# A change to a kernel

A Trainium2 kernel in raw Bass. Each change is traced through the code before it is run; then its result is given, and at the end why.

## The inputs

From the reference program:

~~~python
kernel_name = 'mk_adaln_ffn_d1_seqx_r4_2280d0'
~~~

The reference program's inputs, by name, type and shape:

~~~text
x: float32 [64, 64, 512]
cond_2048: float32 [64, 512]
L0_cond_coupling: float32 [512, 512]
L0_cond_bias: float32 [512]
L0_ffn_gate_w: float32 [8, 512]
L0_ffn_gate_bias: float32 [8]
L0_ffn_shared_gw: float32 [1408, 512]
L0_ffn_shared_dw: float32 [512, 704]
L0_ffn_up_w: float32 [8, 704, 512]
L0_ffn_down_w: float32 [8, 512, 352]
~~~

## The kernel

This version passes the check below. Parts that the changes do not touch are left out, as marked.

~~~python
from contextlib import ExitStack
import numpy as np
import concourse.bass as bass
from concourse import mybir
F32 = mybir.dt.float32
F16 = mybir.dt.float16
I32 = mybir.dt.int32
ACT = mybir.ActivationFunctionType
ALU = mybir.AluOpType
AXIS = mybir.AxisListType
P = 128
B, T, N = 64, 64, 512
NC = N // P
E = 8
H = 352
TOKENS = B * T
TILES = TOKENS // P
STEPS = P // B
STAGES = 4
GS = STEPS * STAGES
UP = NC * 2 * H
HK = [(k, min(P, H - k)) for k in range(0, H, P)]
WC = UP + len(HK) * N
DT, EPS, ALPHA, BETA, CLAMP = 0.01, 0.08, 0.7, 0.8, 20.0
STEP = [DT / 2, DT / 2, DT, DT / 6]
SW = 2.0 ** 8
SX = 2.0 ** 11
ST = 2.0 ** 15
SH = 2.0 ** 4
ROW = N + 1 + E
IOW = 16 * -(-ROW // 16)
REGION = TOKENS + P
NO_ROWS = E * REGION
TAGS = 4
SLOTS = (TOKENS * 2 + E * (P - 1)) // P + 1
GROUPS = (2,) * 16
FIRST_OF = [sum(GROUPS[:g]) for g in range(len(GROUPS) + 1)]
GM = max(GROUPS)
assert FIRST_OF[-1] == TILES
def full_tiles(tiles):
    return -(-(2 * P * tiles - E * (P - 1)) // P)
def group_of(tile):
    return sum(first <= tile for first in FIRST_OF[1:])
def listed_groups(n):
    return sum(first < n - 1 for first in FIRST_OF[1:])
FIRST = NC + 1
PIECES = [(2 * H, P)] * NC + [(N, hn) for _, hn in HK]
PIECE_AT = [2 * sum(cols for cols, _ in PIECES[:n]) for n in range(len(PIECES))]
W16 = 2 * WC
AHEAD = 3 * 4 * H
PER = len(PIECES)
NP = (E + 2) * PER
BY_POOL = [n % PER >= (NC if n < 2 * PER else PER // 2) for n in range(NP)]
HI_AT = {1: [0], 2: [1], 3: [2], 4: [3], 5: [4, 5], 6: [6], 7: [7, 8], 8: [9, 10], 9: [11], 10: [12], 11: [13]}
for n in range(2 * PER, NP):
    HI_AT.setdefault(12 + (n - 2 * PER) * 50 // (NP - 2 * PER), []).append(n)
LO_AT = {g + 1: at for g, at in HI_AT.items()}
LOAD_AT = {}
# ... lines 59 to 62 left out
XFIRST_TILE = max(LO_AT) // GS + 1
ROUTE_FIRST = [((), (), (), (), ()),
# ... lines 65 to 71 left out
ROUTE_SECOND = [((), (), (), (25,), (26,)),
# ... lines 73 to 79 left out
ROUTE_LAST = [((), (), (), (), ()),
# ... lines 81 to 87 left out
NROUTE, ENTER = 44, 33
def route_of(tile):
    if tile == TILES:
        return len(GROUPS) - 1, ROUTE_LAST
    if tile in FIRST_OF[1:]:
        return group_of(tile - 1), ROUTE_FIRST
    if tile - 1 in FIRST_OF[1:]:
        return group_of(tile - 2), ROUTE_SECOND
    return None
# ... lines 97 to 101 left out
XTILE = X_AT.index(2)
assert all(X_AT[XTILE:])
XFIRST = X0[TILES + 1]
JOBS0 = [0, 0]
JOB_OF = []
for n in range(1, TILES + 1):
    JOB_OF += [JOBS0[n] + 2 + x for x in range(X_AT[n])]
    JOBS0.append(JOBS0[n] + 2 + X_AT[n])
JOB_OF += [JOBS0[TILES + 1] + x for x in range(SLOTS - XFIRST)]
class Pos:
    def __init__(self, tile, jobs=None, xjobs=None):
        self.tile = tile
        self.jobs0 = JOBS0[tile] if jobs is None else jobs
        self.x0 = X0[tile] if xjobs is None else xjobs
    def tiles(self, per, off=0, local=0):
        return per * (self.tile + off) + local
    def jobs(self, j):
        return self.jobs0 + j
    def xjobs(self, x, per=1, local=0):
        return per * (self.x0 + x) + local
ENDING = Pos(TILES)
def tail_pos(it):
    return Pos(TILES + 1, JOBS0[TILES + 1] + 2 * it, XFIRST + 2 * it)
NTAIL = (SLOTS - XFIRST) // 2
assert SLOTS % 2 == 0
def build(nc, drive, cond, rows, coupling, bias, gate, gate_bias, up, down, out, xs):
    with ExitStack() as ctx:
        def sb(name, shape, dt=F32):
            return ctx.enter_context(nc.sbuf_tensor(name, shape, dt))
        def pb(name, shape, dt=F32):
            return ctx.enter_context(nc.psum_tensor(name, shape, dt))
# ... lines 133 to 145 left out
        th = sb("th", [P, 2, NC, B], F16)
        drv = [sb(f"drv{i}", [P, NC, B]) for i in range(STEPS)]
        qp = sb("qp", [P, 2, NC, P], F16)
        hid = sb("hid", [P, H])
        ht = sb("ht", [P, 2, len(HK), P], F16)
        io = sb("io", [P, 2, GM, IOW])
        res = sb("res", [P, N])
# ... lines 153 to 171 left out
        idx = sb("idx", [P, 2, 2, GM], I32)
        fill_idx = r["o1"][:, 0:E].bitcast(I32)
        todo = sb("todo", [1, 2 * SLOTS], I32)
        tok = [sb(f"tok{i}", [P, 1], I32) for i in range(TAGS)]
        ws = [cols[:, 6 + i:7 + i] for i in range(TAGS)]
        ps_rk = pb("ps_rk", [P, NC, B])
        ps_g = pb("ps_g", [P, 512])
        ps_u = pb("ps_u", [P, 512])
        ps_t = pb("ps_t", [P, len(HK), P])
        ps_y = pb("ps_y", [P, N])
        ps_l = pb("ps_l", [P, 512])
        ps_n = pb("ps_n", [P, 512])
        tanh_bank = pb("tanh", [P, 2, NC, B])
        tanh, cube = tanh_bank[:, 0], tanh_bank[:, 1]
        RANK, TOTAL, LIST = 0, GM * E, GM * E + E
        names = ("blank cond_in consts_in consts set_up zeroed bias_rdy "
# ... lines 188 to 190 left out
                 "tanh_rdy th_rdy tl_rdy sq_rdy rk_mm cubic_rdy base_rdy next_raw q_rdy "
                 "v_rdy w_rdy p_rdy p0_rdy half_base ref_rdy ref2_rdy z_rdy third_rdy drv_in0 drv_in1 d_rdy "
                 "qsum psum1 psum3 psum3a psum4 qh_rdy qp_rdy "
                 "up_mm sg_rdy h_rdy ht_mm hth_rdy hts_rdy y_mm lg_mm sc_rdy route "
                 "chosen_rdy rank_mm idx_rdy list_rdy list_mm todo_rdy "
                 "rows_rdy tags_rdy sending sent10 sent11 sent20 sent21 stored res_in res_rdy "
                 "x_t_in0 x_t_in1 tag_in0 tag_in1 tag_in2 tag_in3 y_rdy y_free fill_rdy fill_in filled_up").split()
        s = {n: ctx.enter_context(nc.semaphore(n)) for n in names}
        first_buf = [half.bitcast(F32) for half in late]
        def all_sent(eng, groups):
            for odd in range(2):
                tiles = sum(GROUPS[odd:groups:2])
                if tiles:
                    eng.wait_ge(s[f"sent1{odd}"], 16 * tiles)
                    eng.wait_ge(s[f"sent2{odd}"], 16 * tiles)
        def p_ready(eng, pos, i):
            k, st = i % STAGES, i // STAGES
            if k == 0:
                eng.wait_ge(s["p0_rdy"], pos.tiles(STEPS, 0, st + 1))
            else:
                eng.wait_ge(s["p_rdy"], pos.tiles(3 * STEPS, 0, 3 * st + k))
        def piece(n):
            e, k = divmod(n, PER)
            cols, pp = PIECES[k]
            at = e * W16 + PIECE_AT[k]
            raw = arena[0:pp, at + AHEAD:at + AHEAD + 2 * cols].bitcast(F32)
            return raw, arena[0:pp, at:at + cols], arena[0:pp, at + cols:at + 2 * cols]
        def up_load(eng, e):
            at = e * W16 + AHEAD
            eng.dma_start(arena[:, at:at + 2 * UP].bitcast(F32), up[e - 2 if e >= 2 else E + e]).then_inc(s[f"w_up{e}"], 16)
        def down_load(eng, e):
            if e == E + 1:
                eng.wait_ge(s["w_lo"], FIRST)
            for k, (h0, hn) in enumerate(HK):
                eng.dma_start(piece(e * PER + NC + k)[0], down[e - 2 if e >= 2 else E + e, h0:h0 + hn, :]).then_inc(
                    s[f"w_down{e}"], 16)
        def split_until(eng, n):
            eng.wait_ge(s["w_lo"], FIRST + n - sum(BY_POOL[:n]))
            if sum(BY_POOL[:n]):
                eng.wait_ge(s["w_lo_pool"], sum(BY_POOL[:n]))
        def piece_hi(eng, n):
            raw, hi, _ = piece(n)
            e, k = divmod(n, PER)
            if k == 0:
                eng.wait_ge(s[f"w_up{e}"], 16)
            if k == NC:
                eng.wait_ge(s[f"w_down{e}"], 16 * len(HK))
            split_until(eng, max(n - 2, 0))
            eng.activation(hi, raw, ACT.Copy, scale=SW).then_inc(s["w_hi"], 1)
        def piece_scaled(eng, n):
            raw, _, _ = piece(n)
            eng.activation(raw, raw, ACT.Copy, scale=SW).then_inc(s["w_scaled"], 1)
        def piece_lo(eng, n):
            raw, hi, lo = piece(n)
            if BY_POOL[n]:
                eng.wait_ge(s["w_scaled"], sum(BY_POOL[:n + 1]))
                eng.tensor_tensor(lo, raw, hi, ALU.subtract).then_inc(s["w_lo_pool"], 1)
                return
            eng.wait_ge(s["w_hi"], FIRST + n + 1)
            eng.scalar_tensor_tensor(lo, raw, SW, hi, ALU.mult, ALU.subtract).then_inc(s["w_lo"], 1)
        first_buf = first_buf + [qp[:].rearrange("p a b c -> p (a b c)").bitcast(F32), hid[:]]
        first_pieces = [(coupling[:, k, :], N, cw[:, 0, k, :], cw[:, 1, k, :]) for k in range(NC)]
        first_pieces.append((gate, NC * E, gw[:, 0].rearrange("p a b -> p (a b)"), gw[:, 1].rearrange("p a b -> p (a b)")))
        block = ctx.enter_context(nc.Block())
        @block.sync
        def _(sp):
            sp.dma_start(q[0][:], cond).then_inc(s["cond_in"], 16)
            for n, (src, cols, _, _) in enumerate(first_pieces):
                sp.dma_start(first_buf[n][:, 0:cols], src).then_inc(s[f"w_in{n}"], 16)
            sp.dma_start(bias_sb[:], bias).then_inc(s["consts_in"], 16)
            sp.dma_start(gb[:], gate_bias.rearrange("(a n) -> a n", a=1).to_broadcast([P, E])).then_inc(s["consts_in"], 16)
# ... lines 262 to 270 left out
            def drive_in(pos, st):
                t = pos.tiles(STEPS, 0, st + STEPS)
                sp.wait_ge(s["qsum"], pos.tiles(3 * STEPS, 0, 3 * st + 2))
                sp.dma_start(drv[st][:], drive[t]).then_inc(s[f"drv_in{st}"], 16)
            def expert_rows_in(pos, x, row):
                slot = pos.xjobs(x)
                if slot >= 2:
                    sp.wait_ge(s["up_mm"], JOB_OF[slot - 2] + 1)
                sp.dma_start_transpose(x_t[slot % 2][:], xs[bass.ds(row, P), 0:N].bitcast(F16)).then_inc(
                    s[f"x_t_in{slot % 2}"], 16)
            def expert_tags_in(pos, x, row, e):
                slot = pos.xjobs(x)
                if slot >= TAGS:
                    sp.wait_ge(s["y_free"], 16 * (slot - TAGS + 1))
                tag_in = s[f"tag_in{slot % TAGS}"]
                sp.dma_start(tok[slot % TAGS][:].bitcast(F32), xs[bass.ds(row, P), N:N + 1],
                             allow_slow_non_contiguous=True).then_inc(tag_in, 16)
                sp.dma_start(ws[slot % TAGS], xs[bass.ds(row, P), bass.ds(e + (N + 1), 1)],
                             allow_slow_non_contiguous=True).then_inc(tag_in, 16)
            def rows_of_state(pos):
                g = group_of(pos.tile - 1)
                j = pos.tile - 1 - FIRST_OF[g]
                sp.wait_ge(s["qp_rdy"], pos.tiles(STEPS))
                if g >= 2 and j == 0:
                    sp.wait_ge(s[f"sent1{g % 2}"], 16 * sum(GROUPS[g % 2:g:2]))
                    sp.wait_ge(s[f"sent2{g % 2}"], 16 * sum(GROUPS[g % 2:g:2]))
                sp.dma_start_transpose(io[:, g % 2, j, 0:N].bitcast(F16).rearrange("p (c n) -> p c n", n=P),
                                       qp[:].rearrange("p a k t -> p (a k t)")).then_inc(s["rows_rdy"], 16)
            def listed(pos, x0, x1, off, most):
                at, n = pos.xjobs(x0, 1, off), x1 - x0
                _, found = nc.values_load_multi_w_load_instructions(
                    todo[0:1, at:at + n],
                    engines=[mybir.EngineType.SP], min_val=0, max_val=most)
                return dict(zip(range(x0, x1), found))
            def rows_of(pos, x0, x1):
                return listed(pos, x0, x1, 0, NO_ROWS)
            def experts_of(pos, x0, x1):
                return listed(pos, x0, x1, SLOTS, E - 1)
            def residual_in(pos):
                r0 = pos.tiles(P, -1)
                sp.wait_ge(s["stored"], pos.tiles(16))
                sp.dma_start(res[:], rows[r0:r0 + P, :]).then_inc(s["res_in"], 16)
            def result_out(pos):
                r0 = pos.tiles(P, -1)
                sp.wait_ge(s["res_rdy"], pos.tiles(1))
                sp.dma_start(out[r0:r0 + P, :], res[:]).then_inc(s["stored"], 16)
            def tile_part(pos, chain, ffn, experts, last=False):
                if ffn:
                    rows_of_state(pos)
                if experts:
                    listed_now = listed_groups(pos.tile)
                    sp.wait_ge(s["todo_rdy"], listed_now)
                    row = rows_of(pos, 0, 3 if last else 2)
                    all_sent(sp, listed_now)
                    expert_rows_in(pos, 0, row[0])
                    e = experts_of(pos, 0, 3 if last else 2)
                for i in range(GS):
                    if pos.tiles(GS, 0, i) in LOAD_AT:
                        e, is_up = LOAD_AT[pos.tiles(GS, 0, i)]
                        (up_load if is_up else down_load)(sp, e + 2)
                    if ffn and i == 1:
                        residual_in(pos)
                    if chain and i == 3:
                        drive_in(pos, 0)
                    if experts and i == 3:
                        expert_rows_in(pos, 1, row[1])
                        expert_tags_in(pos, 0, row[0], e[0])
                    if ffn and i == 6:
                        result_out(pos)
                    if chain and i == 7:
                        drive_in(pos, 1)
                    if experts and i == 7:
                        expert_tags_in(pos, 1, row[1], e[1])
                    if last and i == 6:
                        all_sent(sp, len(GROUPS))
                        sp.dma_start(io[:, 0, 0, 0:ROW], xs[NO_ROWS:NO_ROWS + P, :]).then_inc(s["fill_in"], 16)
                    if last and i == 7:
                        expert_rows_in(pos, 2, row[2])
                return (row[2], e[2]) if last else None
# ... lines 350 to 353 left out
                    split_until(sp, NP)
                tile_part(Pos(n), n < TILES - 1, n > 0, X_AT[n] > 0)
            third_job = tile_part(ENDING, False, True, True, True)
            sp.wait_ge(s["todo_rdy"], len(GROUPS))
            pos = tail_pos(0)
            expert_rows_in(pos, 1, rows_of(pos, 1, 2)[1])
            expert_tags_in(pos, 0, *third_job)
            sp.wait_ge(s["filled_up"], 16 * E)
            sp.wait_ge(s["todo_rdy"], len(GROUPS) + 1)
            for it in range(1, NTAIL):
                pos = tail_pos(it)
# ... lines 365 to 374 left out
        def _(pool):
# ... lines 376 to 427 left out
            def send_rows(g, j):
                pool.wait_ge(s["rows_rdy"], 16 * (FIRST_OF[g] + j + 1))
                pool.wait_ge(s["tags_rdy"], g + 1)
                pool.wait_ge(s["idx_rdy"], g + 1)
                pool.sem_inc(s["sending"], 1)
                for a in range(2):
                    pool.indirect_dma_start(
                        out=xs[:, :], out_offset=bass.IndirectOffsetOnAxis(ap=idx[:, g % 2, a, j:j + 1], axis=0),
                        in_=io[:, g % 2, j, 0:ROW], in_offset=None).then_inc(s[f"sent{a + 1}{g % 2}"], 16)
            def fill_up(experts):
                for e in experts:
                    pool.indirect_dma_start(
                        out=xs[:, :], out_offset=bass.IndirectOffsetOnAxis(ap=fill_idx[:, e:e + 1], axis=0),
                        in_=io[:, 0, 0, 0:ROW], in_offset=None).then_inc(s["filled_up"], 16)
            def add_result(pos, x):
                if pos.x0 + x > 0:
                    pool.wait_ge(s["y_free"], pos.xjobs(x, 16, 0))
                pool.wait_ge(s["y_rdy"], pos.xjobs(x, 1, 1))
                pool.sem_inc(s["sending"], 1)
                pool.indirect_dma_start(
                    out=out[:, :], out_offset=bass.IndirectOffsetOnAxis(ap=tok[pos.xjobs(x) % TAGS][:, 0:1], axis=0),
                    in_=y[pos.xjobs(x) % 2][:], in_offset=None, compute_op=ALU.add).then_inc(s["y_free"], 16)
            def tile_part(pos, chain, before):
                for i in range(GS):
                    if chain:
                        stage(pos, i)
                    for n in LO_AT.get(pos.tiles(GS, 0, i), ()):
                        if BY_POOL[n]:
                            piece_lo(pool, n)
                    if before and i == 0:
                        pool.wait_ge(s["stored"], pos.tiles(16))
                        add_result(pos, -2)
                    if before and i == 2:
                        add_result(pos, -1)
                    if chain and pos.tile - 1 in FIRST_OF[1:] and i in (2, 4):
                        send_rows(group_of(pos.tile - 2), i // 2 - 1)
                    if not chain and i in (5, 6):
                        send_rows(len(GROUPS) - 1, i - 5)
                    if not chain and i == 7:
                        pool.wait_ge(s["fill_in"], 16)
                        pool.wait_ge(s["fill_rdy"], 1)
                        fill_up(range(E // 2))
# ... lines 470 to 482 left out
        def _(act):
# ... lines 484 to 497 left out
            def velocity(pos, i):
                g, k = pos.tiles(GS, 0, i), i % STAGES
                act.wait_ge(s["v_rdy"], g + 1)
                act.activation(vel[:], vel[:], ACT.Copy, scale=STEP[k] * EPS * BETA).then_inc(s["w_rdy"], 1)
            def third(pos, st):
                act.wait_ge(s["z_rdy"], pos.tiles(STEPS, 0, st + 1))
                act.activation(drv[st][:], drv[st][:], ACT.Copy, scale=1.0 / 3.0).then_inc(s["third_rdy"], 1)
            tanh_of(Pos(0), 0)
            for n, (_, cols, hi, _) in enumerate(first_pieces):
                act.wait_ge(s[f"w_in{n}"], 16)
                act.activation(hi, first_buf[n][:, 0:cols], ACT.Copy, scale=SW).then_inc(s["w_hi"], 1)
            def gate_of(pos, j):
                act.wait_ge(s["up_mm"], pos.jobs(j) + 1)
                act.activation(hid[:], ps_g[:, 0:H], ACT.Silu, scale=1.0 / (SW * SX)).then_inc(s["sg_rdy"], 1)
            def hidden_lead(pos, j):
                act.wait_ge(s["ht_mm"], pos.jobs(j) + 1)
                act.activation(ht[:, 0], ps_t[:], ACT.Copy).then_inc(s["hth_rdy"], 1)
            def scores(pos):
                g = group_of(pos.tile - 1)
                m = GROUPS[g] * E
                act.wait_ge(s["lg_mm"], pos.tiles(1))
                act.activation(r["z"][:, 0:m], ps_l[:, 0:m], ACT.Copy, scale=1.0 / (SW * SX))
                act.activation(r["zt"][:, 0:m], ps_l[:, 0:m], ACT.Silu, scale=1.0 / (SW * SX))
                act.activation(r["sc"][:, 0:m], ps_l[:, 0:m], ACT.Tanh, scale=0.5 / (SW * SX)).then_inc(s["sc_rdy"], 1)
            def weighted(pos, x, j):
                act.wait_ge(s["y_mm"], pos.jobs(j) + 1)
                slot = pos.xjobs(x)
                act.wait_ge(s[f"tag_in{slot % TAGS}"], 32 * (slot // TAGS + 1))
                if slot >= 2:
                    act.wait_ge(s["y_free"], 16 * (slot - 1))
                act.activation(y[slot % 2][:], ps_y[:], ACT.Identity, scale=ws[slot % TAGS]).then_inc(s["y_rdy"], 1)
            def tile_part(pos, chain, ffn, experts, before):
                for i in range(GS):
                    if chain and i % STAGES:
                        velocity(pos, i)
                    if before and i == 0:
                        hidden_lead(pos, -1)
                    if ffn and i in (1, 3):
                        gate_of(pos, i // 2)
                    if experts and i in (5, 7):
                        gate_of(pos, i // 2)
                    if ffn and i in (2, 4):
                        hidden_lead(pos, i // 2 - 1)
                    if experts and i == 6:
                        hidden_lead(pos, 2)
                    if chain and i % STAGES == 0:
                        velocity(pos, i)
                    for n in HI_AT.get(pos.tiles(GS, 0, i), ()):
                        piece_hi(act, n)
                    if chain:
                        tanh_of(pos, i + 1)
                        for n in HI_AT.get(pos.tiles(GS, 0, i), ()):
                            if BY_POOL[n]:
                                piece_scaled(act, n)
                        if i % STAGES == 1:
                            third(pos, i // STAGES)
                        if i % STAGES == STAGES - 1:
                            st = i // STAGES
                            if ffn and st == 0:
                                act.wait_ge(s["rows_rdy"], pos.tiles(16))
                            act.activation(qp[:, 0, :, st * B:(st + 1) * B], q[0][:], ACT.Copy,
                                           scale=SX).then_inc(s["qh_rdy"], 1)
                    if pos.tile in FIRST_OF[1:] and i == 0:
                        scores(pos)
                    if before and i == 1:
                        weighted(pos, -1, -1)
                    if experts and i == 7:
                        weighted(pos, 0, 2)
            def tail_part(pos):
                for x in range(2):
                    gate_of(pos, x)
                    weighted(pos, x - 1, x - 1)
                    hidden_lead(pos, x)
            for n in range(TILES + 1):
                if n == 1:
                    act.wait_ge(s["stored"], 16)
                tile_part(Pos(n), n < TILES, n > 0, X_AT[n] > 0, n > 0 and X_AT[n - 1] > 0)
            pos = tail_pos(0)
            hidden_lead(pos, -1)
            for it in range(NTAIL):
                tail_part(tail_pos(it))
            weighted(Pos(0, JOBS0[TILES + 1] + 2 * NTAIL, SLOTS), -1, -1)
        @block.vector
        def _(dve):
# ... lines 582 to 594 left out
            def next_tile(pos):
                return Pos(pos.tile + 1)
            def drive_of(pos, st):
                dve.wait_ge(s[f"drv_in{st}"], pos.tiles(16, 0, 16))
                stt(drv[st][:], drv[st][:], DT / 2, bias_sb[:].rearrange("p (c o) -> p c o", o=1).to_broadcast([P, NC, B]),
                    ALU.mult, ALU.add).then_inc(s["d_rdy"], 1)
# ... lines 601 to 629 left out
            def next_state(pos, i):
                k, st = i % STAGES, i // STAGES
                g, t = pos.tiles(GS, 0, i), pos.tiles(STEPS, 0, st)
                if k == 2:
                    dve.wait_ge(s["v_rdy"], g + 1)
                    dve.wait_ge(s["qsum"], 3 * t + 1)
                dve.wait_ge(s["base_rdy"], g + 1)
                dve.wait_ge(s["rk_mm"], g + 1)
                if k == 3:
                    stt(base[:], ps_rk[:], STEP[k] / (SW * ST), base[:], ALU.mult, ALU.add).then_inc(s["next_raw"], 1)
                    dve.wait_ge(s["next_raw"], t + 1)
                    dve.tensor_scalar(q[0][:], base[:], -CLAMP, CLAMP, ALU.max, ALU.min).then_inc(s["q_rdy"], 1)
                else:
                    stt(q[k + 1][:], ps_rk[:], STEP[k] / (SW * ST), base[:], ALU.mult, ALU.add).then_inc(s["q_rdy"], 1)
# ... lines 644 to 659 left out
            def tanh_rest(pos, i):
                dve.wait_ge(s["sq_rdy"], pos.tiles(GS, 0, i + 2))
                stt(th[:, 1], tanh, ST, th[:, 0], ALU.mult, ALU.subtract).then_inc(s["tl_rdy"], 1)
            def state_rest(pos, st, off=0):
                cols = slice(st * B, (st + 1) * B)
                dve.wait_ge(s["qh_rdy"], pos.tiles(STEPS, off, st + 1))
                stt(qp[:, 1, :, cols], q[0][:], SX, qp[:, 0, :, cols], ALU.mult, ALU.subtract).then_inc(s["qp_rdy"], 1)
            def end_of_tile(pos):
                state_rest(pos, STEPS - 1, -1)
                if pos.tile - 2 in FIRST_OF[1:]:
                    list_out(listed_groups(pos.tile))
            def routing(g, numbers, skipped=0):
# ... lines 672 to 675 left out
                def by_tile(t):
                    return t.rearrange("p (a e) -> p a e", e=E)
                def of_token(t):
                    return t[:, 0:m].rearrange("p (a o) -> p a o", o=1).to_broadcast([P, m, E])
                def of_expert(t):
                    return t[:].rearrange("p (o e) -> p o e", o=1).to_broadcast([P, m, E])
                for n in numbers:
# ... lines 683 to 772 left out
                    if n == 43:
                        ins = stt(code[:], fresh[:], float(P), code[:], ALU.mult, ALU.add)
                    ins.then_inc(s["route"], 1)
                    if n == NROUTE - 1:
                        tt(lst, lst, lv, ALU.add).then_inc(s["list_rdy"], 1)
            def list_out(nth):
                dve.wait_ge(s["list_mm"], nth)
                dve.tensor_copy(todo[:], ps_n[0:1, LIST:LIST + 2 * SLOTS]).then_inc(s["todo_rdy"], 1)
            def hidden(pos, j):
                dve.wait_ge(s["sg_rdy"], pos.jobs(j) + 1)
                stt(hid[:], ps_u[:, 0:H], SH / (SW * SX), hid[:], ALU.mult, ALU.mult).then_inc(s["h_rdy"], 1)
            def hidden_rest(pos, j):
                dve.wait_ge(s["hth_rdy"], pos.jobs(j) + 1)
                tt(ht[:, 1], ps_t[:], ht[:, 0], ALU.subtract).then_inc(s["hts_rdy"], 1)
            def shared_out(pos):
                dve.wait_ge(s["y_mm"], pos.jobs(1) + 1)
                dve.wait_ge(s["res_in"], pos.tiles(16))
                stt(res[:], ps_y[:], 1.0 / (SW * SH), res[:], ALU.mult, ALU.add).then_inc(s["res_rdy"], 1)
            def tile_part(pos, chain, ffn, experts, before, more):
                g, table = route_of(pos.tile) or (0, ROUTE_LAST)
                routed = route_of(pos.tile) is not None
                for i in range(GS):
                    if chain:
                        base_of(pos, i, ffn)
                    else:
                        if i == 0:
                            end_of_tile(pos)
                        for at in table[i][:2]:
                            routing(g, at)
                    if chain and i == STAGES:
                        state_rest(pos, 0)
                    if ffn and i == 3 or experts and i == 7:
                        hidden(pos, i // 2)
                    if routed:
                        routing(g, table[i][2])
                    if ffn and i == 6:
                        shared_out(pos)
                    if chain:
                        next_state(pos, i)
                    if routed:
                        routing(g, table[i][3])
                    if chain:
                        sums(pos, i)
                        if i == 0:
                            drive_of(pos, 1)
                        if i == STAGES and more:
                            drive_of(next_tile(pos), 0)
                    if ffn and i == 1 or experts and i == 5:
                        hidden(pos, i // 2)
                    for n in LO_AT.get(pos.tiles(GS, 0, i), ()):
                        if not BY_POOL[n]:
                            piece_lo(dve, n)
                    if before and i == 0:
                        hidden_rest(pos, -1)
                    if ffn and i in (2, 4):
                        hidden_rest(pos, i // 2 - 1)
                    if experts and i == 6:
                        hidden_rest(pos, 2)
                    if chain:
                        tanh_rest(pos, i)
                    if routed:
                        routing(g, table[i][4])
                    if not chain and i == 5:
                        dve.tensor_scalar(fill_idx[:], count[:], slots_of, None, ALU.add).then_inc(s["fill_rdy"], 1)
            def tail_part(pos, flush=False):
                for x in range(2):
                    if flush and x == 1:
                        dve.wait_ge(s[f"x_t_in{(XFIRST + 1) % 2}"], 16 * ((XFIRST + 1) // 2 + 1))
                        list_out(len(GROUPS) + 1)
                    hidden(pos, x)
                    hidden_rest(pos, x)
            dve.wait_ge(s["set_up"], 1)
            drive_of(Pos(0), 0)
            for n in range(TILES + 1):
# ... lines 847 to 849 left out
                          n > 0 and X_AT[n - 1] > 0, n < TILES - 1)
            list_out(len(GROUPS))
            pos = tail_pos(0)
            hidden_rest(pos, -1)
            dve.wait_ge(s["todo_rdy"], len(GROUPS))
            dve.tensor_scalar(fresh[:], rem[:], 0.5, None, ALU.is_ge).then_inc(s["route"], 1)
            routing(len(GROUPS), range(ENTER, NROUTE), ENTER - 1)
            tail_part(pos, True)
# ... lines 858 to 860 left out
        def _(pe):
# ... lines 862 to 875 left out
            PAIRS = ((0, 0), (0, 1), (1, 0))
            def router(pos):
                at = (pos.tile - 1 - FIRST_OF[group_of(pos.tile - 1)]) * E
                pe.wait_ge(s["qp_rdy"], pos.tiles(STEPS))
                for k in range(NC):
                    for a, b in PAIRS:
                        last = mm(ps_l[:, at:at + E], qp[:, a, k], gw[:, b, k], start=k == 0 and a == b,
                                  stop=k == NC - 1 and a == 1)
                last.then_inc(s["lg_mm"], 1)
            def up_of(pos, j, x, weights):
                for k in range(NC):
                    for a, b in PAIRS:
                        for half, ps in enumerate((ps_g, ps_u)):
                            last = mm(ps[:, 0:H], x[:, a, k], weights(P, b, (2 * k + half) * H, H),
                                      start=k == 0 and a == b, stop=k == NC - 1 and a == 1)
                last.then_inc(s["up_mm"], 1)
            def turn_of(pos, j):
                pe.wait_ge(s["h_rdy"], pos.jobs(j) + 1)
                for k, (h0, hn) in enumerate(HK):
                    last = pe.transpose(ps_t[0:hn, k], hid[:, h0:h0 + hn], ident[:])
                last.then_inc(s["ht_mm"], 1)
            def down_of(pos, j, weights, first=True, final=True):
                pe.wait_ge(s["hts_rdy"], pos.jobs(j) + 1)
                for k, (_, hn) in enumerate(HK):
                    for a, b in PAIRS:
                        last = mm(ps_y[:], ht[0:hn, a, k], weights(hn, b, UP + k * N, N),
                                  start=first and k == 0 and a == b, stop=final and k == len(HK) - 1 and a == 1)
                last.then_inc(s["y_mm"], 1)
            def w_at(b, c):
                if c < UP:
                    k, at = divmod(c, 2 * H)
                    return PIECE_AT[k] + b * 2 * H + at
                return PIECE_AT[NC + (c - UP) // N] + b * N
            def shared(a):
                return lambda pp, b, c, n: w[0:pp, a, w_at(b, c):w_at(b, c) + n]
            def expert(e):
                return lambda pp, b, c, n: w[0:pp, 2:][0:pp, bass.ds(e, 1), w_at(b, c):w_at(b, c) + n].rearrange("p o c -> p (o c)")
            def expert_up(pos, x, j, e):
                slot = pos.xjobs(x)
                pe.wait_ge(s[f"x_t_in{slot % 2}"], 16 * (slot // 2 + 1))
                up_of(pos, j, x_t[slot % 2][:].rearrange("p (a b) c -> p a b c", a=2), expert(e))
            def ranks(g):
                m = GROUPS[g]
                pe.wait_ge(s["tags_rdy"], g + 1)
                for back in range(m):
                    mm(ps_n[:, RANK + back * E:RANK + m * E], (ones if back else upper)[:], chosen[:, 0:(m - back) * E],
                       start=back == 0, stop=back == m - 1)
                for j in range(m):
                    last = mm(ps_n[:, TOTAL:TOTAL + E], ones[:], chosen[:, j * E:(j + 1) * E], start=j == 0, stop=j == m - 1)
                last.then_inc(s["rank_mm"], 1)
            def list_row(nth):
                pe.wait_ge(s["list_rdy"], nth)
                for c in range(2):
                    last = mm(ps_n[0:1, LIST + c * SLOTS:LIST + (c + 1) * SLOTS], lst[:, c:c + 1], ident[:, 0:SLOTS],
                              start=True, stop=True)
                last.then_inc(s["list_mm"], 1)
            def experts_of(pos, x0, x1=2):
                at, n = pos.xjobs(x0, 1, SLOTS), x1 - x0
                _, found = nc.values_load_multi_w_load_instructions(
                    todo[0:1, at:at + n],
                    engines=[mybir.EngineType.PE], min_val=0, max_val=E - 1)
                return dict(zip(range(x0, x1), found))
            def tile_part(pos, chain, ffn, experts, before, last=False):
                for i in range(GS):
                    if chain:
                        chain_of(pos, i)
                    if ffn and i == 0:
                        if listed_groups(pos.tile):
                            pe.wait_ge(s["todo_rdy"], listed_groups(pos.tile))
                        if pos.tile == 1:
                            split_until(pe, NC)
                        router(pos)
                        up_of(pos, 0, qp, shared(0))
                        if experts:
                            e = experts_of(pos, -1 if before else 0, 3 if last else 2)
                    if ffn and i == 1:
                        if before:
                            pe.wait_ge(s["y_rdy"], pos.xjobs(-1))
                            down_of(pos, -1, expert(e[-1]))
                        turn_of(pos, 0)
                    if ffn and i == 2:
                        if pos.tile == 1:
                            split_until(pe, PER + NC)
                        up_of(pos, 1, qp, shared(1))
                    if ffn and i == 3:
                        if before:
                            pe.wait_ge(s["y_rdy"], pos.xjobs(0))
                        if pos.tile == 1:
                            split_until(pe, PER)
                        down_of(pos, 0, shared(0), final=False)
                        turn_of(pos, 1)
                    if last and i == 3:
                        ranks(group_of(pos.tile - 1))
                    if experts and i == 4:
                        expert_up(pos, 0, 2, e[0])
                    if ffn and i == 5:
                        if pos.tile == 1:
                            split_until(pe, 2 * PER)
                        down_of(pos, 1, shared(1), first=False)
                    if experts and i == 5:
                        turn_of(pos, 2)
                    if experts and i == 6:
                        expert_up(pos, 1, 3, e[1])
                    if experts and i == 7:
                        pe.wait_ge(s["res_rdy"], pos.tiles(1))
                        down_of(pos, 2, expert(e[0]))
                        turn_of(pos, 3)
                    if chain and i == 6 and pos.tile - 1 in FIRST_OF[1:]:
                        list_row(group_of(pos.tile - 2) + 1)
                    if chain and i == 7 and pos.tile in FIRST_OF[1:]:
                        ranks(group_of(pos.tile - 1))
                    if last and i == 7:
                        list_row(group_of(pos.tile - 1) + 1)
                return e if last else None
            def tail_part(pos, e):
                for x in range(2):
                    expert_up(pos, x, x, e[x])
                    pe.wait_ge(s["y_rdy"], pos.xjobs(x - 1))
                    down_of(pos, x - 1, expert(e[x - 1]))
                    turn_of(pos, x)
# ... lines 996 to 1024 left out
def kernel(x, cond_2048, L0_cond_coupling, L0_cond_bias, L0_ffn_gate_w, L0_ffn_gate_bias, L0_ffn_shared_gw,
# ... lines 1026 to 1028 left out
    def split(a, n):
        return np.ascontiguousarray(a.reshape(n, P, -1).transpose(1, 0, 2))
# ... lines 1031 to 1036 left out
        half = slice(i * H, (i + 1) * H)
# ... lines 1038 to 1051 left out
    aps = [nc.dram_tensor(n, a.shape, F32, kind="ExternalInput").ap() for n, a in arrays.items()]
    out = nc.dram_tensor("result", (TOKENS + P, N), F32, kind="ExternalOutput").ap()
    xs = nc.dram_tensor("expert_rows", (NO_ROWS + P, ROW), F32, kind="Internal").ap()
# ... lines 1055 to 1058 left out
~~~

## The check

Each version is built for the chip and then run in the instruction-level simulator with its race detector on. The run must end, and the outputs must be finite and agree with the reference within bounds. A version can fail by a data race, a semaphore race, a deadlock, NaN or inf, wrong values, a read of memory that it has not written, or a refusal by the build. The simulator fills memory that was never written with NaN and refuses most reads of bytes that still belong to an earlier tile. The race detector takes semaphore waits and drains, with what follows from them, as order. Queue order serves between TensorE's matmuls and transposes, except in the row-tile case below; on another engine it does not order a compute instruction's write after an earlier compute instruction's read, whatever the distance. It also counts as data races, when nothing orders them, two engines on one PSUM bank and 32-partition quadrant, reads included; two matmuls from different row tiles of one tiling mode into one bank and quadrant; and two Pool instructions in which different Q7 cores both read or both write the same 16 partitions, the cores being counted from each operand's start partition. A wait on an engine's compute instruction covers its earlier compute instructions. Most reads of SBUF or PSUM bytes last written under another tensor's name are refused, padding included.

## Change 1, to the kernel above

~~~diff
--- before.py
+++ after.py
@@ -108,6 +108,8 @@
     JOB_OF += [JOBS0[n] + 2 + x for x in range(X_AT[n])]
     JOBS0.append(JOBS0[n] + 2 + X_AT[n])
 JOB_OF += [JOBS0[TILES + 1] + x for x in range(SLOTS - XFIRST)]
+TURNED = JOBS0[TILES + 1]
+assert TURNED % 2 == 0
 class Pos:
     def __init__(self, tile, jobs=None, xjobs=None):
         self.tile = tile
@@ -146,7 +148,9 @@
         th = sb("th", [P, 2, NC, B], F16)
         drv = [sb(f"drv{i}", [P, NC, B]) for i in range(STEPS)]
         qp = sb("qp", [P, 2, NC, P], F16)
-        hid = sb("hid", [P, H])
+        halves = [sb(f"halves{i}", [P, 2, len(HK) * P], F16) for i in range(2)]
+        gate_out = [half[:].rearrange("p a h -> p (a h)")[:, 0:2 * H].bitcast(F32) for half in halves]
+        hid = gate_out[0]
         ht = sb("ht", [P, 2, len(HK), P], F16)
         io = sb("io", [P, 2, GM, IOW])
         res = sb("res", [P, N])
@@ -172,7 +176,8 @@
         idx = sb("idx", [P, 2, 2, GM], I32)
         fill_idx = r["o1"][:, 0:E].bitcast(I32)
         todo = sb("todo", [1, 2 * SLOTS], I32)
-        tok = [sb(f"tok{i}", [P, 1], I32) for i in range(TAGS)]
+        toks = sb("toks", [P, TAGS], I32)
+        tok = [toks[:, i:i + 1] for i in range(TAGS)]
         ws = [cols[:, 6 + i:7 + i] for i in range(TAGS)]
         ps_rk = pb("ps_rk", [P, NC, B])
         ps_g = pb("ps_g", [P, 512])
@@ -181,6 +186,8 @@
         ps_y = pb("ps_y", [P, N])
         ps_l = pb("ps_l", [P, 512])
         ps_n = pb("ps_n", [P, 512])
+        padded = ps_t[:].rearrange("p k t -> p (k t)")
+        prod = padded[:, 0:H]
         tanh_bank = pb("tanh", [P, 2, NC, B])
         tanh, cube = tanh_bank[:, 0], tanh_bank[:, 1]
         RANK, TOTAL, LIST = 0, GM * E, GM * E + E
@@ -191,7 +198,7 @@
                  "tanh_rdy th_rdy tl_rdy sq_rdy rk_mm cubic_rdy base_rdy next_raw q_rdy "
                  "v_rdy w_rdy p_rdy p0_rdy half_base ref_rdy ref2_rdy z_rdy third_rdy drv_in0 drv_in1 d_rdy "
                  "qsum psum1 psum3 psum3a psum4 qh_rdy qp_rdy "
-                 "up_mm sg_rdy h_rdy ht_mm hth_rdy hts_rdy y_mm lg_mm sc_rdy route "
+                 "up_mm sg_rdy h_rdy ht_in ht_mm hth_rdy hts_rdy y_mm lg_mm sc_rdy route "
                  "chosen_rdy rank_mm idx_rdy list_rdy list_mm todo_rdy "
                  "rows_rdy tags_rdy sending sent10 sent11 sent20 sent21 stored res_in res_rdy "
                  "x_t_in0 x_t_in1 tag_in0 tag_in1 tag_in2 tag_in3 y_rdy y_free fill_rdy fill_in filled_up").split()
@@ -248,7 +255,7 @@
                 return
             eng.wait_ge(s["w_hi"], FIRST + n + 1)
             eng.scalar_tensor_tensor(lo, raw, SW, hi, ALU.mult, ALU.subtract).then_inc(s["w_lo"], 1)
-        first_buf = first_buf + [qp[:].rearrange("p a b c -> p (a b c)").bitcast(F32), hid[:]]
+        first_buf = first_buf + [qp[:].rearrange("p a b c -> p (a b c)").bitcast(F32), hid]
         first_pieces = [(coupling[:, k, :], N, cw[:, 0, k, :], cw[:, 1, k, :]) for k in range(NC)]
         first_pieces.append((gate, NC * E, gw[:, 0].rearrange("p a b -> p (a b)"), gw[:, 1].rearrange("p a b -> p (a b)")))
         block = ctx.enter_context(nc.Block())
@@ -283,7 +290,7 @@
                 if slot >= TAGS:
                     sp.wait_ge(s["y_free"], 16 * (slot - TAGS + 1))
                 tag_in = s[f"tag_in{slot % TAGS}"]
-                sp.dma_start(tok[slot % TAGS][:].bitcast(F32), xs[bass.ds(row, P), N:N + 1],
+                sp.dma_start(tok[slot % TAGS].bitcast(F32), xs[bass.ds(row, P), N:N + 1],
                              allow_slow_non_contiguous=True).then_inc(tag_in, 16)
                 sp.dma_start(ws[slot % TAGS], xs[bass.ds(row, P), bass.ds(e + (N + 1), 1)],
                              allow_slow_non_contiguous=True).then_inc(tag_in, 16)
@@ -306,6 +313,13 @@
                 return listed(pos, x0, x1, 0, NO_ROWS)
             def experts_of(pos, x0, x1):
                 return listed(pos, x0, x1, SLOTS, E - 1)
+            def halves_turned(pos, j):
+                n = pos.jobs(j)
+                sp.wait_ge(s["hts_rdy"], n + 1)
+                if n:
+                    sp.wait_ge(s["y_mm"], n)
+                sp.dma_start_transpose(ht[:].rearrange("p a k t -> p (a k) t"),
+                                       halves[n % 2][:].rearrange("p a h -> p (a h)")).then_inc(s["ht_in"], 16)
             def residual_in(pos):
                 r0 = pos.tiles(P, -1)
                 sp.wait_ge(s["stored"], pos.tiles(16))
@@ -315,6 +329,8 @@
                 sp.wait_ge(s["res_rdy"], pos.tiles(1))
                 sp.dma_start(out[r0:r0 + P, :], res[:]).then_inc(s["stored"], 16)
             def tile_part(pos, chain, ffn, experts, last=False):
+                if pos.tile > XTILE:
+                    halves_turned(pos, -1)
                 if ffn:
                     rows_of_state(pos)
                 if experts:
@@ -330,6 +346,10 @@
                         (up_load if is_up else down_load)(sp, e + 2)
                     if ffn and i == 1:
                         residual_in(pos)
+                    if ffn and i in (2, 4):
+                        halves_turned(pos, i // 2 - 1)
+                    if experts and i == 6:
+                        halves_turned(pos, 2)
                     if chain and i == 3:
                         drive_in(pos, 0)
                     if experts and i == 3:
@@ -354,8 +374,9 @@
                     split_until(sp, NP)
                 tile_part(Pos(n), n < TILES - 1, n > 0, X_AT[n] > 0)
             third_job = tile_part(ENDING, False, True, True, True)
+            pos = tail_pos(0)
+            halves_turned(pos, -1)
             sp.wait_ge(s["todo_rdy"], len(GROUPS))
-            pos = tail_pos(0)
             expert_rows_in(pos, 1, rows_of(pos, 1, 2)[1])
             expert_tags_in(pos, 0, *third_job)
             sp.wait_ge(s["filled_up"], 16 * E)
@@ -445,7 +466,7 @@
                 pool.wait_ge(s["y_rdy"], pos.xjobs(x, 1, 1))
                 pool.sem_inc(s["sending"], 1)
                 pool.indirect_dma_start(
-                    out=out[:, :], out_offset=bass.IndirectOffsetOnAxis(ap=tok[pos.xjobs(x) % TAGS][:, 0:1], axis=0),
+                    out=out[:, :], out_offset=bass.IndirectOffsetOnAxis(ap=tok[pos.xjobs(x) % TAGS], axis=0),
                     in_=y[pos.xjobs(x) % 2][:], in_offset=None, compute_op=ALU.add).then_inc(s["y_free"], 16)
             def tile_part(pos, chain, before):
                 for i in range(GS):
@@ -507,10 +528,19 @@
                 act.wait_ge(s[f"w_in{n}"], 16)
                 act.activation(hi, first_buf[n][:, 0:cols], ACT.Copy, scale=SW).then_inc(s["w_hi"], 1)
             def gate_of(pos, j):
-                act.wait_ge(s["up_mm"], pos.jobs(j) + 1)
-                act.activation(hid[:], ps_g[:, 0:H], ACT.Silu, scale=1.0 / (SW * SX)).then_inc(s["sg_rdy"], 1)
+                n = pos.jobs(j)
+                act.wait_ge(s["up_mm"], n + 1)
+                if pos.tile > TILES:
+                    act.wait_ge(s["ht_in"], 16 * (TURNED - 1))
+                elif n >= 2:
+                    act.wait_ge(s["ht_in"], 16 * (n - 1))
+                act.activation(hid if pos.tile > TILES else gate_out[n % 2], ps_g[:, 0:H], ACT.Silu, scale=1.0 / (SW * SX)).then_inc(s["sg_rdy"], 1)
             def hidden_lead(pos, j):
-                act.wait_ge(s["ht_mm"], pos.jobs(j) + 1)
+                n = pos.jobs(j)
+                act.wait_ge(s["h_rdy"], n + 1)
+                act.activation(halves[n % 2][:, 0], padded, ACT.Copy).then_inc(s["hth_rdy"], 1)
+            def turned_lead(pos, j):
+                act.wait_ge(s["ht_mm"], pos.jobs(j) - TURNED + 1)
                 act.activation(ht[:, 0], ps_t[:], ACT.Copy).then_inc(s["hth_rdy"], 1)
             def scores(pos):
                 g = group_of(pos.tile - 1)
@@ -530,16 +560,12 @@
                 for i in range(GS):
                     if chain and i % STAGES:
                         velocity(pos, i)
-                    if before and i == 0:
-                        hidden_lead(pos, -1)
                     if ffn and i in (1, 3):
                         gate_of(pos, i // 2)
                     if experts and i in (5, 7):
                         gate_of(pos, i // 2)
-                    if ffn and i in (2, 4):
-                        hidden_lead(pos, i // 2 - 1)
-                    if experts and i == 6:
-                        hidden_lead(pos, 2)
+                    if ffn and i == 3 or experts and i == 7:
+                        hidden_lead(pos, i // 2)
                     if chain and i % STAGES == 0:
                         velocity(pos, i)
                     for n in HI_AT.get(pos.tiles(GS, 0, i), ()):
@@ -557,6 +583,8 @@
                                 act.wait_ge(s["rows_rdy"], pos.tiles(16))
                             act.activation(qp[:, 0, :, st * B:(st + 1) * B], q[0][:], ACT.Copy,
                                            scale=SX).then_inc(s["qh_rdy"], 1)
+                    if ffn and i == 1 or experts and i == 5:
+                        hidden_lead(pos, i // 2)
                     if pos.tile in FIRST_OF[1:] and i == 0:
                         scores(pos)
                     if before and i == 1:
@@ -567,13 +595,11 @@
                 for x in range(2):
                     gate_of(pos, x)
                     weighted(pos, x - 1, x - 1)
-                    hidden_lead(pos, x)
+                    turned_lead(pos, x)
             for n in range(TILES + 1):
                 if n == 1:
                     act.wait_ge(s["stored"], 16)
                 tile_part(Pos(n), n < TILES, n > 0, X_AT[n] > 0, n > 0 and X_AT[n - 1] > 0)
-            pos = tail_pos(0)
-            hidden_lead(pos, -1)
             for it in range(NTAIL):
                 tail_part(tail_pos(it))
             weighted(Pos(0, JOBS0[TILES + 1] + 2 * NTAIL, SLOTS), -1, -1)
@@ -780,8 +806,14 @@
                 dve.tensor_copy(todo[:], ps_n[0:1, LIST:LIST + 2 * SLOTS]).then_inc(s["todo_rdy"], 1)
             def hidden(pos, j):
                 dve.wait_ge(s["sg_rdy"], pos.jobs(j) + 1)
-                stt(hid[:], ps_u[:, 0:H], SH / (SW * SX), hid[:], ALU.mult, ALU.mult).then_inc(s["h_rdy"], 1)
+                last = pos.tile > TILES
+                stt(hid if last else prod, ps_u[:, 0:H], SH / (SW * SX), hid if last else gate_out[pos.jobs(j) % 2],
+                    ALU.mult, ALU.mult).then_inc(s["h_rdy"], 1)
             def hidden_rest(pos, j):
+                n = pos.jobs(j)
+                dve.wait_ge(s["hth_rdy"], n + 1)
+                tt(halves[n % 2][:, 1], padded, halves[n % 2][:, 0], ALU.subtract).then_inc(s["hts_rdy"], 1)
+            def turned_rest(pos, j):
                 dve.wait_ge(s["hth_rdy"], pos.jobs(j) + 1)
                 tt(ht[:, 1], ps_t[:], ht[:, 0], ALU.subtract).then_inc(s["hts_rdy"], 1)
             def shared_out(pos):
@@ -807,6 +839,8 @@
                         routing(g, table[i][2])
                     if ffn and i == 6:
                         shared_out(pos)
+                    if ffn and i == 2 or experts and i == 6:
+                        hidden_rest(pos, i // 2 - 1)
                     if chain:
                         next_state(pos, i)
                     if routed:
@@ -822,12 +856,8 @@
                     for n in LO_AT.get(pos.tiles(GS, 0, i), ()):
                         if not BY_POOL[n]:
                             piece_lo(dve, n)
-                    if before and i == 0:
-                        hidden_rest(pos, -1)
-                    if ffn and i in (2, 4):
-                        hidden_rest(pos, i // 2 - 1)
-                    if experts and i == 6:
-                        hidden_rest(pos, 2)
+                    if ffn and i == 3 or experts and i == 7:
+                        hidden_rest(pos, i // 2)
                     if chain:
                         tanh_rest(pos, i)
                     if routed:
@@ -840,7 +870,7 @@
                         dve.wait_ge(s[f"x_t_in{(XFIRST + 1) % 2}"], 16 * ((XFIRST + 1) // 2 + 1))
                         list_out(len(GROUPS) + 1)
                     hidden(pos, x)
-                    hidden_rest(pos, x)
+                    turned_rest(pos, x)
             dve.wait_ge(s["set_up"], 1)
             drive_of(Pos(0), 0)
             for n in range(TILES + 1):
@@ -850,7 +880,6 @@
                           n > 0 and X_AT[n - 1] > 0, n < TILES - 1)
             list_out(len(GROUPS))
             pos = tail_pos(0)
-            hidden_rest(pos, -1)
             dve.wait_ge(s["todo_rdy"], len(GROUPS))
             dve.tensor_scalar(fresh[:], rem[:], 0.5, None, ALU.is_ge).then_inc(s["route"], 1)
             routing(len(GROUPS), range(ENTER, NROUTE), ENTER - 1)
@@ -895,7 +924,11 @@
                     last = pe.transpose(ps_t[0:hn, k], hid[:, h0:h0 + hn], ident[:])
                 last.then_inc(s["ht_mm"], 1)
             def down_of(pos, j, weights, first=True, final=True):
-                pe.wait_ge(s["hts_rdy"], pos.jobs(j) + 1)
+                n = pos.jobs(j)
+                if n < TURNED:
+                    pe.wait_ge(s["ht_in"], 16 * (n + 1))
+                else:
+                    pe.wait_ge(s["hts_rdy"], n + 1)
                 for k, (_, hn) in enumerate(HK):
                     for a, b in PAIRS:
                         last = mm(ps_y[:], ht[0:hn, a, k], weights(hn, b, UP + k * N, N),
@@ -952,7 +985,6 @@
                         if before:
                             pe.wait_ge(s["y_rdy"], pos.xjobs(-1))
                             down_of(pos, -1, expert(e[-1]))
-                        turn_of(pos, 0)
                     if ffn and i == 2:
                         if pos.tile == 1:
                             split_until(pe, PER + NC)
@@ -963,7 +995,6 @@
                         if pos.tile == 1:
                             split_until(pe, PER)
                         down_of(pos, 0, shared(0), final=False)
-                        turn_of(pos, 1)
                     if last and i == 3:
                         ranks(group_of(pos.tile - 1))
                     if experts and i == 4:
@@ -972,14 +1003,11 @@
                         if pos.tile == 1:
                             split_until(pe, 2 * PER)
                         down_of(pos, 1, shared(1), first=False)
-                    if experts and i == 5:
-                        turn_of(pos, 2)
                     if experts and i == 6:
                         expert_up(pos, 1, 3, e[1])
                     if experts and i == 7:
                         pe.wait_ge(s["res_rdy"], pos.tiles(1))
                         down_of(pos, 2, expert(e[0]))
-                        turn_of(pos, 3)
                     if chain and i == 6 and pos.tile - 1 in FIRST_OF[1:]:
                         list_row(group_of(pos.tile - 2) + 1)
                     if chain and i == 7 and pos.tile in FIRST_OF[1:]:
~~~

### Trace

1. The diff, in its order:
- `TURNED`: number of jobs before the tail, asserted even.
- `halves[0..1]` [P,2,384] F16; `gate_out` views their first 1408 bytes as F32 [P,352]; `hid` becomes `gate_out[0]`.
- Four `tok` tensors become `toks`.
- `padded` and `prod` view bank ps_t, 384 and 352 columns.
- New semaphore `ht_in`; `first_buf` uses the new `hid`; tag DMA and `add_result` index `tok` as an AP.
- SP: `halves_turned` (DMA transpose halves→ht) at tile start, i=2, 4, 6, and before the tail.
- ACT: `gate_of` waits on ht_in and alternates buffers; `hidden_lead` waits h_rdy and writes `halves[n % 2][:, 0]`; `turned_lead` keeps the old form for the tail; calls moved.
- DVE: `hidden` writes `prod` in ps_t; `hidden_rest` writes halves; `turned_rest` in the tail; calls moved.
- PE: `down_of` waits on ht_in for n < TURNED; every `turn_of` outside the tail is removed.

2. Shapes. The source is [128,768] F16, the destination `ht` as [128,6,128]. The form is that of `rows_of_state`: chunk (a k), column h becomes partition h. A half is 384 = 3*128 columns, so a=1 begins at chunk 3, which matches `ht[.., a, k]`. Two-byte data, SBUF destination and an SP queue meet the DMA transpose limits the Trainium skill gives under "DMA: Bandwidth & Descriptors". All printed transposes are issued by SP, so there is one stream. `gate_out`: 704 F16 are 352 F32. `first_buf[4][:, 0:32]` fits. Growth is about 1.6 KB and the SBUF total cannot be formed.

3. Does the padding have a writer? `padded` columns 352:384 are read by `hidden_lead` but `prod` writes only 0:352. The earlier code read `ps_t[:]` though partitions 96..127 of k=2 had no transpose writing them, so some initialising line is among those left out. Its extent is unseen and remains open. The values land in ht partitions 96..127 of k=2, and `ht[0:hn]` with hn=96 does not use them.

4. Reuse of halves. Job 0: gate to halves0, `hidden` reads it and incs h_rdy; `hidden_lead` waits h_rdy 1 before overwriting bytes 0..767; `hidden_rest` waits hth_rdy 1 before bytes 768..1535. Job 2 returns to halves0: `act.wait_ge(s["ht_in"], 16 * (n - 1))` is 16, job 0's transpose complete. Can two transposes share ht_in in flight? Job n's waits `y_mm >= n`, which follows `down_of` of n-1, itself behind ht_in 16*n. Only one is in flight, so the count is exact.

5. Destination `ht`: the same y_mm wait protects PE's reads of job n-1. In the tail, `turned_lead(0)` waits ht_mm 1, after PE's `down_of(-1)`, which took ht_in 16*TURNED. ht_mm restarts at zero and `pos.jobs(j) - TURNED + 1` is 1 for tail job 0. hth_rdy and hts_rdy run on continuously. `hid` is halves0 there; its last non-tail user is TURNED-2, covered by 16*(TURNED-1).

6. Could SP block? An ordinary tile with experts: at its start it waits on hts_rdy of the previous tile's fourth job (DVE i=7) and y_mm of its third (PE i=7). i=2 needs `hidden_rest(0)` at DVE i=2 and `down_of(-1)` at PE i=1; i=4 needs DVE i=3 and PE i=3; i=6 needs DVE i=6 and PE i=5. `result_out` at i=6 needs `shared_out`, which DVE issues ahead of `hidden_rest(2)`. `drive_in` at i=3 and 7 feeds later DVE work. No cycle appears.

7. ps_t on ACT and DVE. `hidden(n)` overwrites what `hidden_lead(n-1)` read on ACT; `sg_rdy` comes from a later ACT instruction, so that is ordered. What `hidden_rest(n-1)` read on DVE needs a wait, since DVE queue order does not count there. Tile 16, jobs 0 and 1: `hidden_rest(0)` at i=2, then `next_state` incs q_rdy, and `tanh_rest(2)` waits sq_rdy for the tanh of that state before `hidden(1)` at i=3. It is covered through the chain (tanh_of is partly left out). In the ENDING tile no chain runs; there only `routing` calls stand between, and they are left out.

8. Waits lost with `turn_of`. It held `pe.wait_ge(s["h_rdy"], pos.jobs(j) + 1)`, and h_rdy follows both `gate_of` reading ps_g and `hidden` reading ps_u. `up_of` for the next job writes both banks and has no wait of its own. What now holds it back?

Ordinary tile, job 0 to job 1: DVE issues `hidden(0)` at i=1 and then `tanh_rest(1)`, which incs tl_rdy. PE's step i=2 begins with `chain_of(2)`, which uses that th half; its wait is in a left-out body, but the dependency on it is one the passing chain needs. A wait for tl_rdy covers DVE's earlier `hidden(0)`, and with it ACT's gate read. The same covers job 1 before i=4, job 2 before i=6, and job 3 before the next tile.

9. The ENDING tile, chain False in SP's call and `n < TILES` on ACT. The PE call is among left-out lines, but the other engines produce no chain data there, so PE has none either. PE, printed lines:
- i=0: todo_rdy, `router` (qp_rdy), `up_of(pos, 0, ...)` fills ps_g and ps_u, inc up_mm.
- i=1: `pe.wait_ge(s["y_rdy"], pos.xjobs(-1))` counts results already written; `down_of(pos, -1, ...)` waits ht_in for the previous tile's last job, whose transpose needs hts_rdy of that job only.
- i=2: tile is not 1, so no `split_until`; `up_of(pos, 1, qp, shared(1))` starts writing `ps_g[:, 0:H]` and `ps_u[:, 0:H]`.

Meanwhile ACT's `gate_of(0)` reads ps_g after up_mm, and DVE's `hidden(0)` reads ps_u after sg_rdy. No wait on PE follows either read. In the old code `turn_of(pos, 0)` at i=1 supplied it. The write and the reads are unordered, in the same bytes and on one PSUM bank and quadrant.

10. Can another semaphore close it? ht_in for job 0 is first waited by `down_of(pos, 0)` at PE i=3, after that write. y_rdy for xjobs(-1) precedes ACT's current gate: `weighted(pos, -1, -1)` is issued after it and is waited only at i=3. So nothing closes it. A similar gap follows in ENDING: `expert_up` j=3 against job 2. The Trainium skill, in its PSUM page, warns that a TensorE write beside another engine's read of the same bank and quadrant is a collision and calls for a semaphore guard.

11. Weighing. Buffers, counts and DMA transposes hold. The gap in step 9 is in printed lines and independent of the unseen ones apart from chain being off. The padding in step 3 could show earlier if its initialisation were narrow, but nothing printed says so. The forecast is a data race on ps_g/ps_u in the ENDING tile.

Verdict before the run: it fails with a data race (chance of passing: 6 in 100).

### Result

The version failed with a data race.

~~~text
PsumBankConflict: PSUM bank conflict (core 0): Activation READ(ps_g) and the earlier PE WRITE(ps_g) both use PSUM bank 1, partitions 0-31, and nothing orders them: the earlier instruction is PE instruction #16427 and engine Activation is only synchronized with PE instructions through #16407.
Prior Instruction I-41509 :  PE Matmult out=[dt.float32@ps_g_set:[[512, 128], [1, 352]]] in=[dt.float16@arena_set+10112:[[91264, 128], [1, 352]], dt.float16@qp_set+640:[[1024, 128], [1, 128]]] start_tensor_calc=False stop_tensor_calc=False tile_size=(128, 128) tile_position=(0, 0) 
Current Instruction I-9875 : ACT Activation wait:S[ht_in]>=1744 out=[dt.float32@halves0_set:[[384, 128], [1, 352]]] in=[dt.float32@ps_g_set:[[512, 128], [1, 352]], 0, 0.0000019073486328125, 0] func=ActivationFunctionType.Silu  update:S[sg_rdy]++1
~~~

## Trying a fix

Step 9 found this fault. `ht_in>=1744` makes the reader job 110. PE #16427 is the eleventh matmul of `up_of(pos, 1, qp, shared(1))`, after job 0's #16407 and nine from `down_of`. `up_of` needs `h_rdy` of the preceding job; `hidden` needs `hts_rdy` for step 7's open reuse.

~~~diff
--- before.py
+++ after.py
@@ -806,4 +806,6 @@
                 dve.tensor_copy(todo[:], ps_n[0:1, LIST:LIST + 2 * SLOTS]).then_inc(s["todo_rdy"], 1)
             def hidden(pos, j):
+                if pos.jobs(j):
+                    dve.wait_ge(s["hts_rdy"], pos.jobs(j))
                 dve.wait_ge(s["sg_rdy"], pos.jobs(j) + 1)
                 last = pos.tile > TILES
@@ -913,4 +915,6 @@
                 last.then_inc(s["lg_mm"], 1)
             def up_of(pos, j, x, weights):
+                if pos.jobs(j):
+                    pe.wait_ge(s["h_rdy"], pos.jobs(j))
                 for k in range(NC):
                     for a, b in PAIRS:
~~~

`h_rdy` at n follows the reads of both `ps_g` and `ps_u` by job n-1, so every next `up_of` is ordered. The PE waits come no earlier than the removed `turn_of` waits, and `hidden_rest` of n-1 always precedes `hidden` of n on DVE, so no cycle is expected. The remaining risks are the uninitialised extent of the `ps_t` padding, an ordering in ENDING or the tail that the first fault hid, and left-out lines. A pass is likely. Chance of passing: 77 in 100.

The patched version passed the check.

The pass bears out the missing `h_rdy` order; the patched version was not run on a chip. The wait in `up_of` cures the race without moving work. The overlap that it forbids, of a job's up matmuls with the previous job's reads of `ps_g` and `ps_u`, is the fault itself. The `hts_rdy` wait in `hidden` was not run alone. The cause says `hidden` "needs" it, but that rests on left-out `routing` waits and is not proven.

## Why change 1 failed

The deciding rule is the check's: two engines on one PSUM bank and quadrant must be ordered, reads included. Before the change, `turn_of(pos, 0)` waited for `h_rdy` between job 0's `up_of` and job 1's, which kept PE off `ps_g` and `ps_u` until both were read. The Trainium skill's PSUM page says the chip raises `PSUM_COLLISION` and returns wrong data when two engines meet on a bank and quadrant; job 0's values could also be overwritten before they are read. On a chip the results could be wrong if the two accesses meet in time or the write comes first (not run).

The trace in hindsight. The forecast was right: step 8 found the lost wait, and step 9 followed it to the failing pair. Step 9 says that the last job's transpose needs "hts_rdy of that job only", but `halves_turned` also waits on `y_mm`; that is a count of PE work and orders neither read. Steps 8 and 9 leaned on the left-out `chain_of` and on the left-out PE call; the message's instruction numbers support the absence of a chain there. Step 10's further gap, job 3 of ENDING against job 2, would have the same cause; the added wait in `up_of` covers it. The padding in step 3 is unchanged in the patched version, so it does not fail this check. The `ps_t` rewrite in ENDING in step 7 is different: the patched version adds a wait there, so its pass does not show whether the left-out `routing` calls already gave that order.

To carry over. When a stage is taken off an engine's queue, list what its waits also protected, here the PSUM banks that the same engine's next matmuls overwrite. Then test the last tile, where the chain's semaphores no longer give order by accident.
